# A change to a kernel

A Trainium2 kernel in raw Bass. Each change is traced through the code before it is run; then its result is given, and at the end why.

## The inputs

From the reference program:

~~~python
kernel_name = 'mk_gnn_ffn_d4_gnn_r8_38f386'
~~~

The reference program's inputs, by name, type and shape:

~~~text
x: float32 [6250, 256]
src: int32 [100000]
dst: int32 [100000]
edge_weight: float32 [100000]
L0_ffn_gate_w: float32 [256, 8]
L0_ffn_gate_b: float32 [8]
L0_ffn_w1: float32 [8, 256, 1024]
L0_ffn_b1: float32 [8, 1024]
L0_ffn_w2: float32 [8, 1024, 256]
L0_ffn_b2: float32 [8, 256]
L1_gnn_W: float32 [256, 256]
L1_gnn_a_left: float32 [8, 32]
L1_gnn_a_right: float32 [8, 32]
L1_ffn_weight: float32 [256, 256]
L1_ffn_bias: float32 [256]
L2_gnn_W: float32 [256, 256]
L2_gnn_b: float32 [256]
L2_gnn_bn_w: float32 [256]
L2_gnn_bn_b: float32 [256]
L2_ffn_gate_w: float32 [256, 8]
L2_ffn_gate_b: float32 [8]
L2_ffn_W1: float32 [8, 256, 512]
L2_ffn_b1: float32 [8, 512]
L2_ffn_W2: float32 [8, 512, 256]
L2_ffn_b2: float32 [8, 256]
L3_gnn_W_gcn: float32 [256, 64]
L3_gnn_b_gcn: float32 [64]
L3_gnn_g0: float32 [64]
L3_gnn_beta0: float32 [64]
L3_gnn_W1: float32 [64, 256]
L3_gnn_a_src1: float32 [4, 64]
L3_gnn_a_dst1: float32 [4, 64]
L3_gnn_b1: float32 [256]
L3_gnn_g1: float32 [256]
L3_gnn_beta1: float32 [256]
L3_gnn_W2: float32 [256, 256]
L3_gnn_a_src2: float32 [4, 64]
L3_gnn_a_dst2: float32 [4, 64]
L3_gnn_b2: float32 [256]
L3_gnn_g2: float32 [256]
L3_gnn_beta2: float32 [256]
L3_ffn_Wg: float32 [256, 8]
L3_ffn_bg: float32 [8]
L3_ffn_W1: float32 [8, 256, 512]
L3_ffn_b1: float32 [8, 512]
L3_ffn_W2: float32 [8, 512, 256]
L3_ffn_b2: float32 [8, 256]
~~~

## The kernel

This version passes the check below. Parts that the changes do not touch are left out, as marked.

~~~python
import numpy as np
import concourse.bass as bass
from concourse import mybir
from contextlib import ExitStack
F32 = mybir.dt.float32
BF16 = mybir.dt.bfloat16
I32 = mybir.dt.int32
ALU = mybir.AluOpType
ACT = mybir.ActivationFunctionType
AX = mybir.AxisListType
DVE, PE, ACTE, SPE = mybir.EngineType.DVE, mybir.EngineType.PE, mybir.EngineType.Activation, mybir.EngineType.SP
P = 128
N_NODES, D, N_EDGES = 6250, 256, 100000
NT = -(-N_NODES // P)
GROUP = 7
# ... lines 16 to 24 left out
BIG = 1e30
# ... lines 26 to 41 left out
    def sb(self, name, shape, dt=F32):
        return self.stack.enter_context(self.nc.sbuf_tensor(f"{self.name}_{name}", shape, dt))
    def ps(self, name, shape, dt=F32):
        return self.stack.enter_context(self.nc.psum_tensor(f"{self.name}_{name}", shape, dt))
    def sem(self, name):
        self.sems.append(self.nc.alloc_semaphore(f"{self.name}_{name}"))
        return self.sems[-1]
class Chain:
    def __init__(self, eng, sem, base=0):
        self.eng, self.sem, self.base, self.n = eng, sem, base, 0
    def do(self, ins, wait=True):
        ins.then_inc(self.sem, 1)
        self.n += 1
        if wait:
            self.eng.wait_ge(self.sem, self.base + self.n)
def by_two(eng, n, body):
    with eng.Fori(0, n // 2) as i:
        body(2 * i, 0)
        body(2 * i + 1, 1)
    if n % 2:
        body(n - 1, 0)
def dram_view(ap, offset, dims):
    return bass.AP(tensor=ap.tensor, offset=offset, ap=[list(d) for d in dims])
def registers(nc, engine, values, most, waited):
    if waited:
        _, loaded = nc.values_load_multi_w_load_instructions(values, engines=(engine,), min_val=0, max_val=most)
    else:
        _, loaded = nc.values_load_multi_w_load_instructions(values, engines=(engine,), min_val=0, max_val=most,
                                                             skip_runtime_bounds_check_because="the program has made them itself, in this range")
# ... lines 71 to 88 left out
            def _(dv):
                nc.vector.memset(g.x[:, NT - 1, :], 0.0).then_inc(pad, 1)
                dv.wait_ge(seq, 1)
                nc.vector.tensor_copy(g.iota[:, :], iota_i[:, :]).then_inc(placed, 1)
# ... lines 93 to 98 left out
        self.start, self.start_next, self.not_first, self.not_last, self.seen, self.seen_b, self.tmp = (
            ph.sb(n, [P, NC, J], BF16) for n in ("start", "start_next", "not_first", "not_last", "seen", "seen_b", "edge_tmp"))
# ... lines 101 to 103 left out
        self.more, self.more_to, self.more_from = ph.sb("more", [1, NC]), ph.sb("more_to", [1, NC]), ph.sb("more_from", [1, NC])
# ... lines 105 to 107 left out
        self.tri = ph.sb("tri", [NT, NT])
# ... lines 109 to 111 left out
        self.block, self.block_i, self.part_i, self.chunk_i = (
            ph.sb("block", [P, NT]), ph.sb("block_i", [P, NT], I32), ph.sb("part_i", [P, NT], I32), ph.sb("chunk_i", [P, NT], I32))
# ... lines 114 to 116 left out
        bank = ph.ps("p_edge", [P, 512])
# ... lines 118 to 164 left out
        V, n = self.nc.vector, self.BLOCKS
# ... lines 166 to 173 left out
        V, ch = self.nc.vector, Chain(dv, self.ops)
        self.ch = ch
# ... lines 176 to 185 left out
        V, ch, around = self.nc.vector, self.ch, self.around
# ... lines 187 to 199 left out
        V, ch = self.nc.vector, self.ch
# ... lines 201 to 214 left out
        V, ch = self.nc.vector, self.ch
# ... lines 216 to 224 left out
        ch.do(V.scalar_tensor_tensor(out=self.rest_of[:, :], in0=self.part_of[:, :], scalar=float(NC), in1=self.chunk_of[:, :], op0=ALU.mult, op1=ALU.add))
        V.tensor_copy(self.block_i[:, :], self.rest_of[:, :]).then_inc(self.listed, 1)
    def scans(self, dv):
        V, ch, g = self.nc.vector, self.ch, self.g
        flat = lambda t: t[:, :, :].rearrange("p c j -> p (c j)")
        seen, seen_b, tmp, not_first, not_last, start, start_next = (
            self.seen, self.seen_b, self.tmp, self.not_first, self.not_last, self.start, self.start_next)
# ... lines 232 to 237 left out
        ch.do(V.tensor_tensor_scan(flat(seen), flat(not_first), flat(start), 0.0, ALU.mult, ALU.max), wait=False)
# ... lines 239 to 245 left out
        V, ch, g = self.nc.vector, self.ch, self.g
        first_at, first_i, more, more_to, more_from = self.first_at, self.first_i, self.more, self.more_to, self.more_from
# ... lines 248 to 265 left out
        V = self.nc.vector
# ... lines 267 to 269 left out
        V, ch, g = self.nc.vector, self.ch, self.g
# ... lines 271 to 273 left out
        ch.do(V.tensor_reduce(out=self.rest_of[:, :], in_=self.found, axis=AX.X, op=ALU.add))
        ch.do(V.scalar_tensor_tensor(out=self.low[:, 0:NT], in0=self.block[:, :], scalar=float(J), in1=self.rest_of[:, :], op0=ALU.mult, op1=ALU.add))
# ... lines 276 to 283 left out
        ch.do(V.scalar_tensor_tensor(out=rest, in0=chunk, scalar=float(J), in1=rest, op0=ALU.mult, op1=ALU.add))
        ch.do(V.scalar_tensor_tensor(out=rest, in0=part, scalar=float((NC - 1) * J), in1=rest, op0=ALU.mult, op1=ALU.add))
# ... lines 286 to 288 left out
        ch.do(V.scalar_tensor_tensor(out=rest, in0=g.no_edges[:, :], scalar=2.0 * EP, in1=rest, op0=ALU.mult, op1=ALU.add))
        ch.do(V.tensor_copy(g.first_edge[:, :], rest))
    def count(self, pe, h):
        mm, n = self.nc.tensor.matmul, self.BLOCKS
# ... lines 293 to 299 left out
        mm = self.nc.tensor.matmul
# ... lines 301 to 305 left out
    def turn(self, pe):
        pe.wait_ge(self.hist_ready, 2)
        self.nc.tensor.transpose(self.p_below, self.below[:, :], self.g.ident[0:NT, 0:NT]).then_inc(self.below_done, 1)
# ... lines 309 to 313 left out
        mm, slide = self.nc.tensor.matmul, self.g.slide
# ... lines 315 to 321 left out
    sb = lambda n, s, d=F32: nc.keep.enter_context(nc.sbuf_tensor(n, s, d))
# ... lines 323 to 325 left out
    g.slide, g.ones, g.iota = sb("slide", [P, 3 * P]), sb("ones", [P, P]), sb("iota", [P, P])
    g.ident = g.slide[:, P:2 * P]
# ... lines 328 to 335 left out
    g.agg_wide = sb("agg", [P, NT + 1, D + 16])
# ... lines 337 to 342 left out
    g.filled = nc.alloc_semaphore("filled")
# ... lines 344 to 349 left out
        self.mean, self.var, self.std, self.gap, self.eps = (ph.sb(n, [P, NT]) for n in ("n_mean", "n_var", "n_std", "n_gap", "n_eps"))
        self.measured, self.ops, self.rooted = ph.sem("n_measured"), ph.sem("n_ops"), ph.sem("n_rooted")
    def tile(self, i):
        one = bass.ds(i, 1)
        flat = lambda t: t.rearrange("p a d -> p (a d)")
        self.nc.vector.bn_stats(flat(self.stats[:, one, :]), flat(self.g.x[:, one, :])).then_inc(self.measured, 1)
    def vector(self, dv):
        V, g = self.nc.vector, self.g
        stats, mean, var, std, gap = (t[:, :] if len(t.shape) == 2 else t for t in (self.stats, self.mean, self.var, self.std, self.gap))
        ch = Chain(dv, self.ops)
# ... lines 360 to 365 left out
        ch.do(V.scalar_tensor_tensor(out=gap, in0=gap, scalar=0.25, in1=gap, op0=ALU.mult, op1=ALU.mult))
        ch.do(V.scalar_tensor_tensor(out=var, in0=var, scalar=1.0 / D, in1=gap, op0=ALU.mult, op1=ALU.add))
        dv.wait_ge(self.rooted, 1)
        ch.do(V.reciprocal(g.rstd[:, :], std))
        ch.do(V.scalar_tensor_tensor(out=g.shift[:, :], in0=mean, scalar=-1.0, in1=g.rstd[:, :], op0=ALU.mult, op1=ALU.mult))
    def scalar(self, ac):
        ac.wait_ge(self.ops, 7)
        self.nc.scalar.activation(self.std[:, :], self.var[:, :], ACT.Sqrt, bias=self.eps[:, 0:1]).then_inc(self.rooted, 1)
class GroupNorms:
    def __init__(self, nc, g, ph, tag="g"):
        self.nc, self.g = nc, g
        self.stats = ph.sb(f"{tag}_stats", [P, NT, 6])
        self.mean, self.var, self.std, self.gap, self.eps = (ph.sb(f"{tag}_{n}", [P, NT]) for n in ("mean", "var", "std", "gap", "eps"))
        self.measured, self.varied, self.rooted, self.fitted = (ph.sem(f"{tag}_{n}") for n in ("measured", "varied", "rooted", "fitted"))
    def start(self, dv):
        self.first, self.second = Chain(dv, self.varied), Chain(dv, self.fitted)
        self.first.do(self.nc.vector.memset(self.eps[:, :], LN_EPS))
    def tile(self, i):
        self.nc.vector.bn_stats(self.stats[:, i, :], self.g.x[:, i, :]).then_inc(self.measured, 1)
    def spread(self, dv, n):
        V, of, do = self.nc.vector, slice(n * GROUP, (n + 1) * GROUP), self.first.do
        stats, mean, var, gap = self.stats[:, of, :], self.mean[:, of], self.var[:, of], self.gap[:, of]
# ... lines 388 to 391 left out
        do(V.tensor_scalar(mean, mean, 0.5, None, ALU.mult), wait=False)
        do(V.scalar_tensor_tensor(out=gap, in0=gap, scalar=0.25, in1=gap, op0=ALU.mult, op1=ALU.mult))
        do(V.scalar_tensor_tensor(out=var, in0=var, scalar=1.0 / D, in1=gap, op0=ALU.mult, op1=ALU.add))
    def root(self, ac, n):
        of = slice(n * GROUP, (n + 1) * GROUP)
        ac.wait_ge(self.varied, 1 + 6 * (n + 1))
        self.nc.scalar.activation(self.std[:, of], self.var[:, of], ACT.Sqrt, bias=self.eps[:, 0:1]).then_inc(self.rooted, 1)
    def fit(self, dv, n):
        V, g, of, do = self.nc.vector, self.g, slice(n * GROUP, (n + 1) * GROUP), self.second.do
        dv.wait_ge(self.rooted, n + 1)
        do(V.reciprocal(g.rstd[:, of], self.std[:, of]))
        do(V.scalar_tensor_tensor(out=g.shift[:, of], in0=self.mean[:, of], scalar=-1.0, in1=g.rstd[:, of], op0=ALU.mult, op1=ALU.mult))
    def wait_fit(self, eng, n):
        eng.wait_ge(self.fitted, 2 * (n + 1))
def normalised(nc, g, out, i):
    return nc.scalar.activation(out, g.x[:, bass.ds(i, 1), :].rearrange("p a d -> p (a d)"), ACT.Identity,
                                scale=g.rstd[:, bass.ds(i, 1)], bias=g.shift[:, bass.ds(i, 1)])
# ... lines 409 to 429 left out
        def normalise(i, s):
            ac.wait_ge(self.turned, i + 1)
            if self.from_x:
                normalised(nc, self.g, self.xn[:, s, :], i).then_inc(self.normal, 1)
            else:
                f = self.g.agg[:, bass.ds(i, 1), 0:self.kb * kp].rearrange("p a d -> p (a d)")
                nc.scalar.activation(self.xn[:, s, :], f, ACT.Identity).then_inc(self.normal, 1)
        def copy(i, s):
            ac.wait_ge(self.turned, i + 3)
            ac.wait_ge(self.multiplied, i + 1)
            nc.scalar.activation(self.xt[0:kp, s, :, :], self.p_x[s][0:kp, :, :], ACT.Identity).then_inc(self.copied, 1)
# ... lines 441 to 453 left out
        def multiply(i, s):
            pe.wait_ge(self.copied, i + 3)
            pe.wait_ge(self.taken, i + 1)
            for b in range(kb):
                last = nc.tensor.matmul(self.out[s][:, :], self.xt[0:kp, s, b, :], rhs[0:kp, b, :], start=(b == 0), stop=(b == kb - 1))
            last.then_inc(self.multiplied, 1)
# ... lines 460 to 485 left out
        def copy(i, s):
            ac.wait_ge(self.turned, i + 1)
            if i >= 2:
                ac.wait_ge(self.multiplied, i - 1)
            nc.scalar.activation(self.xt[:, s, :, :], self.p_x[s][:, :, :], ACT.Identity).then_inc(self.copied, 1)
            if behind is not None:
                behind(i)
# ... lines 493 to 495 left out
        def turn(i, s):
            pe.wait_ge(self.normal, i + 1)
            if i >= 2:
                pe.wait_ge(self.copied, i - 1)
            for b in range(2):
                last = nc.tensor.transpose(self.p_x[s][:, b, :], self.xn[:, s, b * P:(b + 1) * P], self.g.ident[:, :])
            last.then_inc(self.turned, 1)
        def multiply(i, s):
            pe.wait_ge(self.copied, i + 1)
            if i >= 2:
                pe.wait_ge(self.taken, i - 1)
            for b in range(2):
                last = nc.tensor.matmul(self.out[s][:, :], self.xt[:, s, b, :], rhs[:, b, :], start=(b == 0), stop=(b == 1))
            last.then_inc(self.multiplied, 1)
# ... lines 510 to 684 left out
                    def take(n, s):
                        room(n, s)
                        for u in range(GROUP):
                            take_tile(n, s, u)
                    in_groups(dv, take)
            @block.scalar
            def _(ac):
                prod.scalar(ac)
# ... lines 693 to 870 left out
                    def do(what, ins):
                        assert ATT[n.n] == what
                        n.do(ins)
# ... lines 874 to 920 left out
                def add(c, tile):
                    dv.wait_ge(shifted, c + 1)
                    for k in range(2):
                        into = g.agg_wide[:, bass.ds(tile + k, 1), 0:W].rearrange("p a w -> p (a w)")
                        V.tensor_tensor(into, into, p_out[k][:, 0:W], ALU.add).then_inc(added, 1)
                    dv.wait_ge(added, 2 * c + 4)
# ... lines 927 to 1122 left out
def linear_layer(nc, g, name, table, heads, eps, w, bias, rows):
    H, C, NG = heads, D // heads, NT // GROUP
    with Phase(nc, name) as ph:
# ... lines 1126 to 1138 left out
        with nc.Block() as block:
# ... lines 1140 to 1176 left out
            def _(dv):
# ... lines 1178 to 1196 left out
                def add(n):
                    x = g.x[:, of(n), :]
                    dv.wait_ge(own_added, n + 1)
                    V.tensor_tensor(x, x, g.agg[:, of(n), 0:D], ALU.add).then_inc(added, 1)
                    dv.wait_ge(added, n + 1)
# ... lines 1202 to 1221 left out
                for n in range(-1, NG + 1):
                    for u in range(GROUP):
                        if n + 1 < NG:
# ... lines 1225 to 1230 left out
                            if u >= 3:
                                for k in ((0, 1), (2, 3), (4, 5), (6,))[u - 3]:
                                    first.tile((n + 1) * GROUP + k)
# ... lines 1234 to 1244 left out
            def _(ac):
                def rows_of(i):
                    if i % GROUP == 0:
                        second.wait_fit(ac, i // GROUP)
                    normalised(nc, g, g.agg[:, i, 0:D], i).then_inc(made, 1)
# ... lines 1250 to 1260 left out
            def _(pe):
                pe.wait_ge(w_loaded, 16)
                for ob in range(2):
                    for ib in range(2):
                        nc.tensor.transpose(p_w[:, 2 * ob + ib, :], w_in[:, ob, ib * P:(ib + 1) * P], g.ident[:, :]).then_inc(turned, 1)
                pe.wait_ge(placed, 4)
# ... lines 1267 to 1313 stand in the diff
class TableWeights:
    def __init__(self, nc, g, ph, w, a_left, a_right, heads, KB, kp):
        self.nc, self.g, self.w, self.sides, self.H, self.KB, self.kp = nc, g, w, (a_left, a_right), heads, KB, kp
        H = heads
# ... lines 1318 to 1322 left out
        bank = ph.ps("p_wa", [P, 512])
# ... lines 1324 to 1334 left out
    def tensor(self, pe):
        nc, kp = self.nc, self.kp
        pe.wait_ge(self.w_loaded, 5 * 16)
        for ib in range(self.KB):
# ... lines 1339 to 1342 left out
            last.then_inc(self.wt, 1)
# ... lines 1344 to 1372 left out
def turned_norm(nc, g, name, kind, bias, gamma, beta, elu=False, heads=0, own_table=None, w=None, table_of=None, table=None, inject=None):
    BN_EPS, NB = 1e-5, 3
# ... lines 1375 to 1378 left out
    C = D // H if H else 0
# ... lines 1380 to 1692 left out
def gcn_table(nc, g, name, w, weights):
    F, NG = 64, NT // GROUP
# ... lines 1695 to 1716 left out
            def _(ac):
                nc.scalar.activation(std[:, :], g.deg[:, :], ACT.Sqrt, bias=g.ones[:, 0:1]).then_inc(rooted, 1)
                prod.scalar(ac)
            @block.tensor
            def _(pe):
                pe.wait_ge(loaded, 16)
                prod.tensor(pe, wsb)
            @block.vector
            def _(dv):
                dv.wait_ge(rooted, 1)
                nc.vector.reciprocal(g.dinv[:, :], std[:, :]).then_inc(ops, 1)
                dv.wait_ge(ops, 1)
                def take(i):
                    dv.wait_ge(prod.multiplied, i + 1)
                    nc.vector.tensor_scalar(g.agg[:, i, F:2 * F], prod.out[i % 2][:, :], g.dinv[:, i:i + 1], None, ALU.mult).then_inc(prod.taken, 1)
                feed.vector(dv, take)
# ... lines 1733 to 1749 left out
CAP = 977
ROOM = 1024
TILES = (2 * N_NODES + E * (P - 1)) // P
AHEAD = 4
OUT = 1000000.0
RW = D + 4
REGION = NP
ROWS = (E - 1) * REGION + TILES * P
BACK = 2 * NP
assert CAP == -(-5 * N_NODES // (4 * E)) and TILES % 2 == 1 and TILES * P > REGION
def pipeline(eng, n, stages, unroll=2, peeled=0, before=None):
# ... lines 1761 to 1771 left out
    with eng.Fori(0, turns) as r:
        if before:
            before(unroll * r + a, unroll)
        for u in range(unroll):
            for lead, f in stages:
# ... lines 1777 to 1797 stand in the diff
        em_i, em, region = ph.sb("em_i", [P, GROUP, E], I32), group("em"), group("region")
        mask = ph.sb("mask", [P, E, GROUP + 1])
        ids_i, ids = ph.sb("ids_i", [P, NT], I32), ph.sb("ids", [P, NT])
        valid, invalid = ph.sb("valid", [P, GROUP]), ph.sb("invalid", [P, GROUP])
# ... lines 1802 to 1832 stand in the diff
                G.iota(ids_i[:, :], [[P, NT]], base=0, channel_multiplier=1).then_inc(seq, 1)
                G.iota(em_i[:, :, :], [[0, GROUP], [1, E]], base=-E, channel_multiplier=0).then_inc(seq, 1)
                G.iota(who_i[:, :], [[1, 1]], base=0, channel_multiplier=1).then_inc(seq, 1)
                G.iota(at_i[:, :], [[1, TILES]], base=0, channel_multiplier=0).then_inc(seq, 1)
                G.memset(tri[:, :], 0.0).then_inc(tri_ready, 1)
# ... lines 1838 to 1905 stand in the diff
                    pe.wait_ge(copied, t + 1)
# ... lines 1907 to 1932 stand in the diff
                V = nc.vector
                ch = Chain(dv, ops)
                dv.wait_ge(seq, 4)
                ch.do(V.tensor_copy(ids[:, :], ids_i[:, :]))
                ch.do(V.tensor_copy(em[:, :, :], em_i[:, :, :]))
                ch.do(V.tensor_copy(who[:, :], who_i[:, :]))
                ch.do(V.tensor_scalar(region[:, :, :], em[:, :, :], float(E), float(REGION), ALU.add, ALU.mult))
                ch.do(V.memset(mask[:, :, :], 1.0))
                ch.do(V.memset(mask[:, :, 0:1], 0.0))
                ch.do(V.memset(cnt[:, 0, :, 0:1], 0.0))
# ... lines 1943 to 2002 stand in the diff
                RT = ROOM // P
                ch.do(V.tensor_scalar(count[:, :], count[:, :], float(CAP), None, ALU.min))
                ch.do(V.tensor_scalar(te[:, 0:RT], at[:, 0:RT], float(P), who[:, 0:1], ALU.mult, ALU.add))
                pen = g.pen[:, 0:E * RT].rearrange("p (e t) -> p e t", e=E)
                ch.do(V.tensor_tensor(pen, te[:, 0:RT].unsqueeze(1).to_broadcast([P, E, RT]), count[:, :].unsqueeze(2).to_broadcast([P, E, RT]), ALU.is_ge))
                ch.do(V.tensor_scalar(g.pen[:, 0:E * RT], g.pen[:, 0:E * RT], OUT, None, ALU.mult))
def front_by_tile(nc, g, name, w, bias, softmax, prefetch):
    K, NG, NR, NV = 2, NT // GROUP, 8, 2
    with Phase(nc, name) as ph:
        wsb, gb = ph.sb("wsb", [P, 2, E]), ph.sb("gb", [P, E])
        xt = ph.sb("xt", [P, 2, 2, P])
        p_x = [ph.ps(f"p_x{s}", [P, 2, P]) for s in range(2)]
        p_log = [ph.ps(f"p_log{s}", [P, GROUP, E]) for s in range(2)]
        p_pos = [ph.ps(f"p_pos{s}", [P, E, GROUP]) for s in range(2)]
        p_tot, p_inv = ph.ps("p_tot", [P, E]), ph.ps("p_inv", [P, 2, TILES])
        score = ph.sb("score", [P, NT, E])
        best, best2, total, gap = (ph.sb(n, [P, NT]) for n in ("best", "best2", "total", "gap"))
        group = lambda n: ph.sb(n, [P, GROUP, E])
        first, second, later, eq, em = (group(n) for n in ("first", "second", "later", "eq", "em"))
        cnt, pre = ph.sb("cnt", [P, 2, E, GROUP + 1]), ph.sb("pre", [P, 2, E, GROUP + 1])
        em_i, mask = ph.sb("em_i", [P, GROUP, E], I32), ph.sb("mask", [P, E, GROUP + 1])
        valid, who_i, who = ph.sb("valid", [P, GROUP]), ph.sb("who_i", [P, 1], I32), ph.sb("who", [P, 1])
# ... lines 2025 to 2027 left out
        row = ph.sb("row", [P, NR, D])
# ... lines 2029 to 2031 left out
        spare = g.agg_wide[:, :, :].rearrange("p t w -> p (t w)")
        end = (NT + 1) * (D + 16)
        at, ind, te, rem, low = (spare[:, end - (k + 1) * TILES:end - k * TILES] for k in range(5))
        count, tiles, bases, more = (ph.sb(n, [P, E]) for n in ("count", "tiles", "bases", "more"))
        count_i = ph.sb("count_i", [P, E], I32)
        tri = ph.sb("tri", [P, P])
        loaded, seq, tri_ready, ops = (ph.sem(n) for n in ("loaded", "seq", "tri_ready", "ops"))
        normal, turned, copied, multiplied, taken, chosen, counted, ranked = (
            ph.sem(n) for n in ("normal", "turned", "copied", "multiplied", "taken", "chosen", "counted", "ranked"))
# ... lines 2041 to 2078 left out
                def normalise(t):
                    if t >= NR:
                        ac.wait_ge(kept[t % NR], 16 * (t // NR))
                        ac.wait_ge(turned, t - NR + 1)
                    normalised(nc, g, row[:, t % NR, :], t).then_inc(normal, 1)
                def copy(t):
                    ac.wait_ge(turned, t + 1)
                    if t >= 2:
                        ac.wait_ge(multiplied, t - 1)
                    nc.scalar.activation(xt[:, t % 2, :, :], p_x[t % 2][:, :, :], ACT.Identity).then_inc(copied, 1)
# ... lines 2089 to 2256 left out
class RoomWeights:
    def __init__(self, nc, own, w1, b1, w2, b2):
# ... lines 2259 to 2264 left out
        self.w_in = [nc.alloc_semaphore(f"e0_w_in{s}") for s in range(2)]
# ... lines 2266 to 2276 left out
class TileWeights:
    def __init__(self, nc, g, own, w1, b1, w2, b2):
# ... lines 2279 to 2283 left out
        F = self.F
# ... lines 2285 to 2441 left out
                def copy(e, s, t):
                    ac.wait_ge(turned, RT * e + t + 1)
                    if not starting(e):
                        ac.wait_ge(up, NU * e - NU + 2)
                    ac.nop(nofuse=True)
                    nc.scalar.activation(xt[s][:, :, t * P:(t + 1) * P], p_x[t % 2][:, :, :], ACT.Identity).then_inc(copied, 1)
# ... lines 2448 to 2521 left out
def experts_by_tile(nc, g, name, wt):
    F, HB = wt.F, wt.HB
# ... lines 2524 to 2549 left out
            def _(sp):
                sp.dma_start(b2s[:, :, :].rearrange("p e f -> p (e f)"), wt.b2.rearrange("(o e) f -> o (e f)", o=1).to_broadcast([P, E * D])).then_inc(b2_in, 16)
# ... lines 2552 to 2576 left out
                def turn(i, s, at):
                    pe.wait_ge(x_in[s], uses(i, s))
                    pe.wait_ge(copied, i + 1)
                    for k in range(2):
                        last = nc.tensor.transpose(p_x[s % 2][:, k, :], xin[:, s, k * P:(k + 1) * P], g.ident[:, :])
                    last.then_inc(turned, 1)
# ... lines 2583 to 2622 left out
                def copy(i, s, at):
                    dv.wait_ge(turned, i + 3)
                    dv.wait_ge(up, i + 1)
                    nc.vector.tensor_copy(xt[:, s % 2, :, :], p_x[s % 2][:, :, :]).then_inc(copied, 1)
# ... lines 2627 to 2632 left out
def combine(nc, g, name, weights, measured=False, out=None):
    K, NG, NB = len(weights), NT // GROUP, 3
    with Phase(nc, name) as ph:
# ... lines 2636 to 2641 left out
        with nc.Block() as block:
# ... lines 2643 to 2662 left out
            def _(dv):
                V = nc.vector
                done = 0
                for n in range(NG):
                    dv.wait_ge(got[n % NB], 16 * K * (n // NB + 1))
                    for k in range(K):
                        if plain:
# ... lines 2670 to 2672 left out
                            V.tensor_tensor(x, x, row[:, n % NB, k, :, :], ALU.add).then_inc(used, 1)
                            done += 1
                        else:
                            for u in range(GROUP):
# ... lines 2677 to 2680 left out
                                V.scalar_tensor_tensor(out=x, in0=row[:, n % NB, k, u, :], scalar=weights[k][:, i:i + 1], in1=x, op0=ALU.mult, op1=ALU.add).then_inc(used, 1)
                                done += 1
                    if measured:
                        dv.wait_ge(used, done)
                        for u in range(GROUP):
                            norms.tile(n * GROUP + u)
# ... lines 2687 to 2689 left out
def setup4(nc, g):
    sb = lambda n, s, d=F32: nc.keep.enter_context(nc.sbuf_tensor(n, s, d))
    dr = lambda n, s, d=F32: nc.dram_tensor(n, s, d, kind="Internal").ap()
    g.weight1, g.weight2 = sb("weight1", [P, NT]), sb("weight2", [P, NT])
    g.pen, g.token, g.goes = sb("pen", [P, TILES]), sb("token", [P, TILES], I32), sb("goes", [P, TILES], I32)
    g.tile_expert = sb("tile_expert", [1, AHEAD + TILES + AHEAD], I32)
    g.expert_rows, g.back, g.rows = dr("expert_rows", [ROWS, RW]), dr("back", [BACK, D]), dr("rows", [NP, D])
# ... lines 2697 to 2703 stand in the diff
def top2_ffn(nc, g, gw, gb, w1, b1, w2, b2, softmax, out=None):
    with ExitStack() as own:
        wt = TileWeights(nc, g, own, w1, b1, w2, b2)
        front_by_tile(nc, g, "r2", gw, gb, softmax, wt.load)
        experts_by_tile(nc, g, "e2", wt)
    if out is not None:
        combine(nc, g, "c2", [None, None], False, out)
TP = EP // P
# ... lines 2712 to 2722 left out
LG = 7
# ... lines 2724 to 2732 left out
def rotations(nc, g):
    with Phase(nc, "rot") as ph:
        spare = g.agg_wide[:, :, :].rearrange("p t w -> p (t w)")
# ... lines 2736 to 2806 left out
        with nc.Block() as block:
# ... lines 2808 to 3193 left out
            def _(pe):
# ... lines 3195 to 3213 left out
                with pe.Fori(0, n) as b:
# ... lines 3215 to 3221 left out
                    for k in range(LEVELS):
                        pe.wait_ge(powered, LEVELS * b + k + 1)
                        now = powers[k % 2]
                        if k < LEVELS - 1:
                            mm(p_l[(k + 1) % 2][:, 0:P], now[:, 1, :], now[:, 0, :], start=True, stop=True)
                            mm(p_l[(k + 1) % 2][:, P:2 * P], now[:, 0, :], now[:, 1, :], start=True, stop=True).then_inc(squared, 1)
                        pe.wait_ge(so, at + (T_MADE if k == 0 else LEVEL + k))
                        mm(p_t[:, 0:D], now[:, 1, :], t[:, :], start=True, stop=True).then_inc(applied, 1)
# ... lines 3230 to 3238 left out
                    for h in range(2):
                        mm(p_m[h][:, 0:D + 1], writes[:, h * P:(h + 1) * P], x[:, :], start=True, stop=True).then_inc(spread, 1)
# ... lines 3241 to 3245 left out
                mm(p_x[:, 0:D], top_row[:, :], m[:, 1, :], start=True, stop=True).then_inc(topped, 1)
                pe.wait_ge(fo, 12)
                for c in range(2):
                    for h in range(2):
                        last_one = nc.tensor.transpose(p_t[:, (2 * c + h) * P:(2 * c + h + 1) * P], m[:, h, c * P:(c + 1) * P], g.ident[:, :])
                last_one.then_inc(m_turned, 1)
def l0_gnn(nc, g):
    with ExitStack() as own:
# ... lines 3254 to 3263 stand in the diff
    setup4(nc, g)
    constants(nc, g)
    l0_gnn(nc, g)
    l0_ffn(nc, g, a)
# ... lines 3268 to 3288 left out
~~~

## The check

Each version is built for the chip and then run in the instruction-level simulator with its race detector on. The run must end, and the outputs must be finite and agree with the reference within bounds. A version can fail by a data race, a semaphore race, a deadlock, NaN or inf, wrong values, a read of memory that it has not written, or a refusal by the build. The simulator fills memory that was never written with NaN and refuses most reads of bytes that still belong to an earlier tile. The race detector takes semaphore waits and drains, with what follows from them, as order. Queue order serves between TensorE's matmuls and transposes, except in the row-tile case below; on another engine it does not order a compute instruction's write after an earlier compute instruction's read, whatever the distance. It also counts as data races, when nothing orders them, two engines on one PSUM bank and 32-partition quadrant, reads included; two matmuls from different row tiles of one tiling mode into one bank and quadrant; and two Pool instructions in which different Q7 cores both read or both write the same 16 partitions, the cores being counted from each operand's start partition. A wait on an engine's compute instruction covers its earlier compute instructions. Most reads of SBUF or PSUM bytes last written under another tensor's name are refused, padding included.

## Change 1, to the kernel above

~~~diff
--- before.py
+++ after.py
@@ -1267,47 +1267,6 @@
                 prod.tensor(pe, wt)
 def tile_of(t, i, n):
     return t[:, bass.ds(i, 1), 0:n].rearrange("p a d -> p (a d)")
-def x_plus_product(nc, g, name, rhs, bias=None):
-    with Phase(nc, name) as ph:
-        prod = Products(nc, g, ph, 2, P, D, True)
-        norms = Norms(nc, g, ph)
-        wide = ph.sb("wide", [P, D])
-        loaded, biased = ph.sem("loaded"), ph.sem("biased")
-        with nc.Block() as block:
-            @block.sync
-            def _(sp):
-                if bias is not None:
-                    sp.dma_start(wide[:, :], bias.rearrange("(o n) -> o n", o=1).to_broadcast([P, D])).then_inc(loaded, 16)
-            @block.scalar
-            def _(ac):
-                prod.scalar(ac)
-                norms.scalar(ac)
-            @block.tensor
-            def _(pe):
-                prod.tensor(pe, rhs)
-            @block.gpsimd
-            def _(gp):
-                if bias is not None:
-                    gp.wait_ge(loaded, 16)
-                    def add(i, s):
-                        x = tile_of(g.x, i, D)
-                        gp.wait_ge(prod.normal, i + 3)
-                        gp.nop(nofuse=True)
-                        nc.gpsimd.tensor_tensor(x, x, wide[:, :], ALU.add).then_inc(biased, 1)
-                    by_two(gp, NT, add)
-            @block.vector
-            def _(dv):
-                nc.vector.sem_inc(prod.taken, 2)
-                def take(i, s):
-                    x = tile_of(g.x, i, D)
-                    dv.wait_ge(prod.multiplied, i + 3)
-                    if bias is not None:
-                        dv.wait_ge(biased, i + 1)
-                    nc.vector.tensor_tensor(x, x, prod.out[s][:, :], ALU.add).then_inc(prod.taken, 1)
-                    dv.wait_ge(prod.taken, i + 3)
-                    norms.tile(i)
-                by_two(dv, NT, take)
-                norms.vector(dv)
 QT = 4
 NQ = -(-NT // QT)
 QW = QT * P
@@ -1777,21 +1736,22 @@
                 f(unroll * r + (a + u + lead), (a + u + lead) % unroll, u + lead)
     for t in range(a + unroll * turns, n - min(leads)):
         step(t)
-def front(nc, g, name, w, bias, top2, softmax, prefetch, room_known=None):
-    K, NG = 1 + top2, NT // GROUP
-    NB = 5 if top2 else NG
+def product_front(nc, g, name, rhs, w, bias, prefetch, room_known):
+    NG, LAG = NT // GROUP, 12
     with Phase(nc, name) as ph:
+        xn, xt = ph.sb("xn", [P, 2, D]), ph.sb("xt", [P, 2, 2, P])
         wsb, gb = ph.sb("wsb", [P, 2, E]), ph.sb("gb", [P, E])
-        xt = ph.sb("xt", [P, 2, 2, P])
-        p_x = [ph.ps(f"p_x{s}", [P, 2, P]) for s in range(2)]
+        rt = ph.sb("rt", [P, 2, 2, P])
+        p_x, p_r = ph.ps("p_x", [P, 2, P]), ph.ps("p_r", [P, 2, P])
+        out = [ph.ps(f"out{s}", [P, D]) for s in range(2)]
         p_log = [ph.ps(f"p_log{s}", [P, GROUP, E]) for s in range(2)]
-        p_pos = [ph.ps(f"p_pos{s}", [P, E, GROUP]) for s in range(2)]
-        p_tot = ph.ps("p_tot", [P, E])
+        p_pos, p_tot = ph.ps("p_pos", [P, E, GROUP]), ph.ps("p_tot", [P, E])
         score = ph.sb("score", [P, NT, E])
-        best, best2, total, gap = (ph.sb(n, [P, NT]) for n in ("best", "best2", "total", "gap"))
-        put = ph.sb("put", [P, K, NT], I32)
+        best, total = ph.sb("best", [P, NT]), ph.sb("total", [P, NT])
+        put = ph.sb("put", [P, NT], I32)
         group = lambda n: ph.sb(n, [P, GROUP, E])
-        first, second, later, eq, tmp, place, over = (group(n) for n in ("first", "second", "later", "eq", "tmp", "place", "over"))
+        eq, place, over = (group(n) for n in ("eq", "place", "over"))
+        first, tmp = ph.sb("first", [P, 2, GROUP, E]), ph.sb("tmp", [P, 2, GROUP, E])
         pick, slot = ph.sb("pick", [P, GROUP]), ph.sb("slot", [P, GROUP])
         cnt = ph.sb("cnt", [P, 2, E, GROUP + 1])
         pre = ph.sb("pre", [P, 2, E, GROUP + 1])
@@ -1802,31 +1762,34 @@
         who_i, who = ph.sb("who_i", [P, 1], I32), ph.sb("who", [P, 1])
         spare = g.agg_wide[:, :, :].rearrange("p t w -> p (t w)")
         end = (NT + 1) * (D + 16)
-        assert NT * RW + 5 * TILES <= end
-        row = ph.sb("row", [P, NB, GROUP, RW]) if top2 else spare[:, 0:NT * RW].rearrange("p (n u w) -> p n u w", n=NG, u=GROUP)
-        at, ind, te, tr, rem = (spare[:, end - (k + 1) * TILES:end - k * TILES] for k in range(5))
+        assert NT * RW + 2 * D + 2 * TILES <= end
+        row = spare[:, 0:NT * RW].rearrange("p (n u w) -> p n u w", n=NG, u=GROUP)
+        at, te = (spare[:, end - (k + 1) * TILES:end - k * TILES] for k in range(2))
         at_i = ph.sb("at_i", [P, TILES], I32)
-        count, tiles, bases, grow, more = (ph.sb(n, [P, E]) for n in ("count", "tiles", "bases", "grow", "more"))
-        count_i = ph.sb("count_i", [P, E], I32)
+        count = ph.sb("count", [P, E])
         tri = ph.sb("tri", [P, P])
+        norms = GroupNorms(nc, g, ph)
         loaded, seq, tri_ready, ops = (ph.sem(n) for n in ("loaded", "seq", "tri_ready", "ops"))
+        fed, fed_turned, fed_copied, summed, added = (ph.sem(n) for n in ("fed", "fed_turned", "fed_copied", "summed", "added"))
         normal, named, turned, copied, multiplied, taken = (
             ph.sem(n) for n in ("normal", "named", "turned", "copied", "multiplied", "taken"))
         chosen, counted, put_ready, weighed, exped, less = (ph.sem(n) for n in ("chosen", "counted", "put_ready", "weighed", "exped", "less"))
-        scattered = [ph.sem(f"scattered{s}") for s in range(NB)]
+        scattered = ph.sem("scattered")
         by_tile = lambda t: t.rearrange("p e t -> p t e")
         flat = lambda t: t.rearrange("p e t -> p (e t)")
         over_e = lambda t: t.unsqueeze(2).to_broadcast([P, GROUP, E])
         tiles_of = lambda n: slice(n * GROUP, (n + 1) * GROUP)
-        weigh_early = softmax and not top2
-        assert top2 or weigh_early
         put_w = D + 2
+        STEPS = NT + LAG
+        ending = lambda t, after: (t - after) % GROUP == GROUP - 1 and 0 <= t - after < NT
+        group_of = lambda t, after: (t - after) // GROUP
+        CHOOSE, COUNT, PLACE = LAG + 1, LAG + 3, LAG + 4
         with nc.Block() as block:
             @block.sync
             def _(sp):
                 sp.dma_start(wsb[:, :, :], w.rearrange("(b p) n -> p b n", p=P)).then_inc(loaded, 16)
                 sp.dma_start(gb[:, :], bias.rearrange("(o n) -> o n", o=1).to_broadcast([P, E])).then_inc(loaded, 16)
-                prefetch(sp, lambda n: sp.wait_ge(put_ready, K * n))
+                prefetch(sp, lambda n: sp.wait_ge(put_ready, n))
             @block.gpsimd
             def _(gp):
                 G = nc.gpsimd
@@ -1838,68 +1801,81 @@
                 gp.wait_ge(tri_ready, 1)
                 G.affine_select(out=tri[:, :], in_=tri[:, :], compare_op=ALU.is_ge, fill=1.0,
                                 base=0, pattern=[[-1, P]], channel_multiplier=1).then_inc(tri_ready, 1)
-                if room_known:
-                    room_known(gp)
+                room_known(gp)
                 for n in range(NG):
                     gp.wait_ge(named, n + 1)
                     gp.wait_ge(normal, GROUP * (n + 1))
-                    if weigh_early:
-                        gp.wait_ge(weighed, n + 1)
-                    for k in range(K):
-                        gp.wait_ge(put_ready, K * n + k + 1)
-                        for u in range(GROUP):
-                            t = n * GROUP + u
-                            gp.indirect_dma_start(g.expert_rows, bass.IndirectOffsetOnAxis(put[:, k, t:t + 1], 0), row[:, n % NB, u, 0:put_w], None,
-                                                  bounds_check=ROWS - 1, oob_is_err=False).then_inc(scattered[n % NB], 16)
-                for s in range(NB):
-                    gp.wait_ge(scattered[s], 16 * K * GROUP * len(range(s, NG, NB)))
+                    gp.wait_ge(weighed, n + 1)
+                    gp.wait_ge(put_ready, n + 1)
+                    for u in range(GROUP):
+                        t = n * GROUP + u
+                        gp.indirect_dma_start(g.expert_rows, bass.IndirectOffsetOnAxis(put[:, t:t + 1], 0), row[:, n, u, 0:put_w], None,
+                                              bounds_check=ROWS - 1, oob_is_err=False).then_inc(scattered, 16)
+                gp.wait_ge(scattered, 16 * NT)
             @block.scalar
             def _(ac):
+                def feed(t):
+                    if t >= 2:
+                        ac.wait_ge(fed_turned, t - 1)
+                    normalised(nc, g, xn[:, t % 2, :], t).then_inc(fed, 1)
+                def copy_fed(t):
+                    ac.wait_ge(fed_turned, t + 1)
+                    if t >= 2:
+                        ac.wait_ge(summed, t - 1)
+                    nc.scalar.activation(xt[:, t % 2, :, :], p_x[:, :, :], ACT.Identity).then_inc(fed_copied, 1)
                 def normalise(t):
                     n, u = divmod(t, GROUP)
-                    if u == 0 and n >= NB:
-                        ac.wait_ge(scattered[n % NB], 16 * K * GROUP * (n // NB))
-                    normalised(nc, g, row[:, n % NB, u, 0:D], t).then_inc(normal, 1)
+                    if u == 0:
+                        norms.wait_fit(ac, n)
+                    normalised(nc, g, row[:, n, u, 0:D], t).then_inc(normal, 1)
                 def name_rows(n):
                     if n == 0:
                         ac.wait_ge(ops, 1)
-                    nc.scalar.activation(row[:, n % NB, :, D:D + 1].rearrange("p t a -> p (t a)"), ids[:, tiles_of(n)], ACT.Identity).then_inc(named, 1)
-                def copy(t):
-                    ac.wait_ge(turned, t + 1)
-                    if t >= 2:
-                        ac.wait_ge(multiplied, t - 1)
-                    nc.scalar.activation(xt[:, t % 2, :, :], p_x[t % 2][:, :, :], ACT.Identity).then_inc(copied, 1)
+                    nc.scalar.activation(row[:, n, :, D:D + 1].rearrange("p t a -> p (t a)"), ids[:, tiles_of(n)], ACT.Identity).then_inc(named, 1)
                 def exps(n):
                     ac.wait_ge(less, n + 1)
-                    nc.scalar.activation(tmp[:, :, :], tmp[:, :, :], ACT.Exp).then_inc(exped, 1)
-                if room_known:
-                    room_known(ac)
-                normalise(0)
-                for t in range(NT):
+                    nc.scalar.activation(tmp[:, n % 2, :, :], tmp[:, n % 2, :, :], ACT.Exp).then_inc(exped, 1)
+                room_known(ac)
+                feed(0)
+                feed(1)
+                copy_fed(0)
+                for t in range(STEPS + 6):
+                    if t + 2 < NT:
+                        feed(t + 2)
+                    if 0 <= t - LAG + 2 < NT:
+                        normalise(t - LAG + 2)
+                        if (t - LAG + 2) % GROUP == 0:
+                            name_rows((t - LAG + 2) // GROUP)
                     if t + 1 < NT:
-                        normalise(t + 1)
-                    copy(t)
-                    n, u = divmod(t, GROUP)
-                    if u == 0:
-                        name_rows(n)
-                    if weigh_early and u == 1 and n >= 1:
-                        exps(n - 1)
-                if weigh_early:
-                    exps(NG - 1)
-                if softmax and top2:
-                    ac.wait_ge(less, 1)
-                    nc.scalar.activation(score[:, :, :], score[:, :, :], ACT.Exp).then_inc(exped, 1)
-                    nc.scalar.activation(gap[:, :], gap[:, :], ACT.Exp).then_inc(exped, 1)
+                        copy_fed(t + 1)
+                    if ending(t, CHOOSE + 1):
+                        exps(group_of(t, CHOOSE + 1))
+                    if ending(t, 1):
+                        norms.root(ac, group_of(t, 1))
             @block.tensor
             def _(pe):
                 mm = nc.tensor.matmul
+                def turn_fed(t):
+                    pe.wait_ge(fed, t + 1)
+                    if t >= 1:
+                        pe.wait_ge(fed_copied, t)
+                    for k in range(2):
+                        last = nc.tensor.transpose(p_x[:, k, :], xn[:, t % 2, k * P:(k + 1) * P], g.ident[:, :])
+                    last.then_inc(fed_turned, 1)
+                def product(t):
+                    pe.wait_ge(fed_copied, t + 1)
+                    if t >= 2:
+                        pe.wait_ge(added, t - 1)
+                    for k in range(2):
+                        last = mm(out[t % 2][:, :], xt[:, t % 2, k, :], rhs[:, k, :], start=(k == 0), stop=(k == 1))
+                    last.then_inc(summed, 1)
                 def turn(t):
                     n, u = divmod(t, GROUP)
                     pe.wait_ge(normal, t + 1)
-                    if t >= 2:
-                        pe.wait_ge(copied, t - 1)
+                    if t >= 1:
+                        pe.wait_ge(copied, t)
                     for k in range(2):
-                        last = nc.tensor.transpose(p_x[t % 2][:, k, :], row[:, n % NB, u, k * P:(k + 1) * P], g.ident[:, :])
+                        last = nc.tensor.transpose(p_r[:, k, :], row[:, n, u, k * P:(k + 1) * P], g.ident[:, :])
                     last.then_inc(turned, 1)
                 def multiply(t):
                     n, u = divmod(t, GROUP)
@@ -1907,26 +1883,29 @@
                     if u == 0 and n >= 2:
                         pe.wait_ge(taken, n - 1)
                     for k in range(2):
-                        last = mm(p_log[n % 2][:, u, :], xt[:, t % 2, k, :], wsb[:, k, :], start=(k == 0), stop=(k == 1))
+                        last = mm(p_log[n % 2][:, u, :], rt[:, t % 2, k, :], wsb[:, k, :], start=(k == 0), stop=(k == 1))
                     last.then_inc(multiplied, 1)
                 def positions(n):
                     s = n % 2
                     pe.wait_ge(chosen, n + 1)
-                    if n >= 2:
-                        pe.wait_ge(put_ready, K * (n - 1))
-                    mm(p_pos[s][:, :, :], tri[:, :], cnt[:, s, :, 1:GROUP + 1], start=True, stop=False)
-                    mm(p_pos[s][:, :, :], g.ones[:, :], pre[:, s, :, 0:GROUP], start=False, stop=True).then_inc(counted, 1)
+                    if n >= 1:
+                        pe.wait_ge(put_ready, n)
+                    mm(p_pos[:, :, :], tri[:, :], cnt[:, s, :, 1:GROUP + 1], start=True, stop=False)
+                    mm(p_pos[:, :, :], g.ones[:, :], pre[:, s, :, 0:GROUP], start=False, stop=True).then_inc(counted, 1)
+                turn_fed(0)
                 pe.wait_ge(loaded, 32)
                 pe.wait_ge(tri_ready, 2)
-                turn(0)
-                for t in range(NT):
+                for t in range(STEPS + 6):
                     if t + 1 < NT:
-                        turn(t + 1)
-                    multiply(t)
-                    n, u = divmod(t, GROUP)
-                    if u == 3 and n >= 1:
-                        positions(n - 1)
-                positions(NG - 1)
+                        turn_fed(t + 1)
+                    if t < NT:
+                        product(t)
+                    if 0 <= t - LAG + 1 < NT:
+                        turn(t - LAG + 1)
+                    if 0 <= t - LAG < NT:
+                        multiply(t - LAG)
+                    if ending(t, COUNT):
+                        positions(group_of(t, COUNT))
                 mm(p_tot[:, :], g.ones[:, :], pre[:, (NG - 1) % 2, :, GROUP], start=True, stop=True).then_inc(counted, 1)
             @block.vector
             def _(dv):
@@ -1943,60 +1922,70 @@
                 ch.do(V.memset(valid[:, :], 1.0))
                 ch.do(V.tensor_scalar(valid[:, GROUP - 1:GROUP], who[:, :], float(LAST), None, ALU.is_lt))
                 ch.do(V.tensor_scalar(invalid[:, :], valid[:, :], -OUT, OUT, ALU.mult, ALU.add))
+                norms.start(dv)
                 dv.wait_ge(loaded, 32)
-                def pick_first(out, scores, peak, last):
-                    ch.do(V.tensor_reduce(out=peak, in_=scores, axis=AX.X, op=ALU.max))
-                    ch.do(V.tensor_tensor(eq[:, :, :], scores, over_e(peak), ALU.is_equal))
-                    ch.do(V.tensor_tensor(eq[:, :, :], eq[:, :, :], em[:, :, :], ALU.mult))
-                    ch.do(V.tensor_reduce(out=pick[:, :], in_=eq[:, :, :], axis=AX.X, op=ALU.min))
-                    ch.do(V.tensor_tensor(out, em[:, :, :], over_e(pick[:, :]), ALU.is_equal))
-                    if last:
-                        ch.do(V.tensor_tensor(out, out, over_e(valid[:, :]), ALU.mult))
-                for n in range(NG):
+                def take(t):
+                    x = g.x[:, t, :]
+                    dv.wait_ge(summed, t + 1)
+                    V.tensor_tensor(x, x, out[t % 2][:, :], ALU.add).then_inc(added, 1)
+                    dv.wait_ge(added, t + 1)
+                    norms.tile(t)
+                def copy(t):
+                    dv.wait_ge(turned, t + 1)
+                    if t >= 2:
+                        dv.wait_ge(multiplied, t - 1)
+                    V.tensor_copy(rt[:, t % 2, :, :], p_r[:, :, :]).then_inc(copied, 1)
+                def choose(n):
                     s, last, gs = n % 2, n == NG - 1, tiles_of(n)
-                    sc = score[:, gs, :]
-                    both = by_tile(cnt[:, s, :, 1:GROUP + 1])
+                    sc, one = score[:, gs, :], first[:, s, :, :]
                     dv.wait_ge(multiplied, GROUP * (n + 1))
                     V.tensor_tensor(sc, p_log[s][:, :, :], gb[:, :].unsqueeze(1).to_broadcast([P, GROUP, E]), ALU.add).then_inc(taken, 1)
                     dv.wait_ge(taken, n + 1)
-                    pick_first(first[:, :, :], sc, best[:, gs], last)
-                    if top2:
-                        if n >= NB:
-                            dv.wait_ge(scattered[n % NB], 16 * K * GROUP * (n // NB))
-                        ch.do(V.tensor_copy(row[:, n % NB, :, D + 1:D + 2].rearrange("p t a -> p (t a)"), pick[:, :]))
-                        ch.do(V.scalar_tensor_tensor(out=later[:, :, :], in0=first[:, :, :], scalar=-BIG, in1=sc, op0=ALU.mult, op1=ALU.add))
-                        pick_first(second[:, :, :], later[:, :, :], best2[:, gs], last)
-                        ch.do(V.tensor_tensor(both, first[:, :, :], second[:, :, :], ALU.add))
-                    else:
-                        ch.do(V.tensor_copy(both, first[:, :, :]))
+                    ch.do(V.tensor_reduce(out=best[:, gs], in_=sc, axis=AX.X, op=ALU.max))
+                    ch.do(V.tensor_tensor(eq[:, :, :], sc, over_e(best[:, gs]), ALU.is_equal))
+                    ch.do(V.tensor_tensor(eq[:, :, :], eq[:, :, :], em[:, :, :], ALU.mult))
+                    ch.do(V.tensor_reduce(out=pick[:, :], in_=eq[:, :, :], axis=AX.X, op=ALU.min))
+                    ch.do(V.tensor_tensor(one, em[:, :, :], over_e(pick[:, :]), ALU.is_equal))
+                    if last:
+                        ch.do(V.tensor_tensor(one, one, over_e(valid[:, :]), ALU.mult))
+                    ch.do(V.tensor_copy(by_tile(cnt[:, s, :, 1:GROUP + 1]), one))
                     V.tensor_tensor_scan(flat(pre[:, s, :, :]), flat(mask[:, :, :]), flat(cnt[:, s, :, :]), 0.0, ALU.mult, ALU.add).then_inc(chosen, 1)
                     dv.wait_ge(chosen, n + 1)
+                    if n >= 1:
+                        dv.wait_ge(counted, n)
                     ch.do(V.tensor_copy(cnt[:, 1 - s, :, 0:1], pre[:, s, :, GROUP:GROUP + 1]))
-                    if weigh_early:
-                        if n >= 1:
-                            dv.wait_ge(weighed, n)
-                        V.tensor_tensor(tmp[:, :, :], sc, over_e(best[:, gs]), ALU.subtract).then_inc(less, 1)
+                    if n >= 2:
+                        dv.wait_ge(weighed, n - 1)
+                    V.tensor_tensor(tmp[:, s, :, :], sc, over_e(best[:, gs]), ALU.subtract).then_inc(less, 1)
+                def put_group(n):
+                    s, last, gs = n % 2, n == NG - 1, tiles_of(n)
                     dv.wait_ge(counted, n + 1)
-                    where = by_tile(p_pos[s][:, :, :])
-                    if not top2:
-                        ch.do(V.tensor_scalar(over[:, :, :], where, CAP - 0.5, OUT, ALU.is_ge, ALU.mult))
+                    where = by_tile(p_pos[:, :, :])
+                    ch.do(V.tensor_scalar(over[:, :, :], where, CAP - 0.5, OUT, ALU.is_ge, ALU.mult))
                     ch.do(V.tensor_tensor(place[:, :, :], where, region[:, :, :], ALU.add))
-                    if not top2:
-                        ch.do(V.tensor_tensor(place[:, :, :], place[:, :, :], over[:, :, :], ALU.add))
-                    for k, chosen_one in enumerate((first, second)[:K]):
-                        ch.do(V.tensor_tensor(eq[:, :, :], chosen_one[:, :, :], place[:, :, :], ALU.mult))
-                        ch.do(V.tensor_reduce(out=slot[:, :], in_=eq[:, :, :], axis=AX.X, op=ALU.add))
-                        if last:
-                            ch.do(V.tensor_tensor(slot[:, :], slot[:, :], invalid[:, :], ALU.add))
-                        V.tensor_copy(put[:, k, gs], slot[:, :]).then_inc(put_ready, 1)
-                        dv.wait_ge(put_ready, K * n + k + 1)
-                    if weigh_early:
-                        dv.wait_ge(exped, n + 1)
-                        ch.do(V.tensor_reduce(out=total[:, gs], in_=tmp[:, :, :], axis=AX.X, op=ALU.add))
-                        V.reciprocal(row[:, n % NB, :, D + 1:D + 2].rearrange("p t a -> p (t a)"), total[:, gs]).then_inc(weighed, 1)
-                if softmax and top2:
-                    ch.do(V.tensor_tensor(gap[:, :], best2[:, :], best[:, :], ALU.subtract))
-                    V.tensor_tensor(score[:, :, :], score[:, :, :], best[:, :].unsqueeze(2).to_broadcast([P, NT, E]), ALU.subtract).then_inc(less, 1)
+                    ch.do(V.tensor_tensor(place[:, :, :], place[:, :, :], over[:, :, :], ALU.add))
+                    ch.do(V.tensor_tensor(eq[:, :, :], first[:, s, :, :], place[:, :, :], ALU.mult))
+                    ch.do(V.tensor_reduce(out=slot[:, :], in_=eq[:, :, :], axis=AX.X, op=ALU.add))
+                    if last:
+                        ch.do(V.tensor_tensor(slot[:, :], slot[:, :], invalid[:, :], ALU.add))
+                    V.tensor_copy(put[:, gs], slot[:, :]).then_inc(put_ready, 1)
+                    dv.wait_ge(put_ready, n + 1)
+                    dv.wait_ge(exped, n + 1)
+                    ch.do(V.tensor_reduce(out=total[:, gs], in_=tmp[:, s, :, :], axis=AX.X, op=ALU.add))
+                    V.reciprocal(row[:, n, :, D + 1:D + 2].rearrange("p t a -> p (t a)"), total[:, gs]).then_inc(weighed, 1)
+                for t in range(STEPS + 6):
+                    if 0 <= t - LAG < NT:
+                        copy(t - LAG)
+                    if t < NT:
+                        take(t)
+                    if ending(t, 0):
+                        norms.spread(dv, group_of(t, 0))
+                    if ending(t, 2):
+                        norms.fit(dv, group_of(t, 2))
+                    if ending(t, CHOOSE):
+                        choose(group_of(t, CHOOSE))
+                    if ending(t, PLACE):
+                        put_group(group_of(t, PLACE))
                 dv.wait_ge(counted, NG + 1)
                 ch.do(V.tensor_copy(count[:, :], p_tot[:, :]))
                 ch.do(V.tensor_copy(at, at_i[:, :]))
@@ -2697,7 +2686,7 @@
 def l0_ffn(nc, g, a):
     with ExitStack() as own:
         wt = RoomWeights(nc, own, *(a["L0_ffn_" + n] for n in ("w1", "b1", "w2", "b2")))
-        front(nc, g, "r0", a["L0_ffn_gate_w"], a["L0_ffn_gate_b"], False, True, wt.first_two, lambda gp: gp.wait_ge(g.filled, 16 * g.fills))
+        product_front(nc, g, "r0", g.mt, a["L0_ffn_gate_w"], a["L0_ffn_gate_b"], wt.first_two, lambda eng: eng.wait_ge(g.filled, 16 * g.fills))
         nc.clear_and_free_semaphores([g.filled])
         nc.all_engine_barrier()
         experts_by_room(nc, g, "e0", wt)
@@ -3254,10 +3243,9 @@
         sb = lambda n, s, d=F32: own.enter_context(nc.sbuf_tensor(n, s, d))
         dr = lambda n, s, d=F32: nc.dram_tensor(n, s, d, kind="Internal").ap()
         g.w_dram = g.a["edge_weight"]
-        g.mt = sb("mt", [P, 2, D])
+        g.mt = g.agg_wide[:, :, :].rearrange("p t w -> p (t w)")[:, NT * RW:NT * RW + 2 * D].rearrange("p (k d) -> p k d", k=2)
         g.late_records, g.steps = dr("late_records", [P * (TP + 2), 4]), dr("steps", [EP + UB, 2 * VAR])
         rotations(nc, g)
-        x_plus_product(nc, g, "l0g", g.mt[:, :, 0:D])
 def gnn_ffn_stack(nc, a, out):
     g = setup(nc, a, out)
     setup3(nc, g)
~~~

### Trace

1. The hunks, in order.
- Hunk 1 deletes `x_plus_product`, with its `Products`, `Norms` and semaphores.
- Hunk 2 renames `front` to `product_front`, LAG = 12. New SBUF `xn`, `rt`. PSUM `p_x`, `p_r`, `p_pos` single, `out` and `p_log` double, `p_tot`. `first` and `tmp` get two slots.
- Hunk 3 puts `row` always in `spare`, adds `GroupNorms`, semaphores `fed`, `fed_turned`, `fed_copied`, `summed`, `added` and one `scattered`. CHOOSE, COUNT, PLACE = 13, 15, 16.
- Hunk 4 changes the GpSimd scatter to one pick. ScalarE gains `feed`, `copy_fed`, `norms.root` and loses `copy`. TensorE gains `turn_fed`, `product`.
- Hunk 5 changes `multiply` to read `rt`, `positions` to wait `put_ready >= n`, and adds a step loop.
- Hunk 6 gives VectorE `take`, `copy`, `choose`, `put_group` and a step loop.
- Hunk 7 changes the call. Hunk 8 makes `g.mt` a view of `agg_wide` and drops the deleted call.

2. Numbers. NT = 49, NG = 7, loops run t = 0..66. `TILES` with E = 8 (CAP 977 = ceil(31250/32)) is (12500+1016)//128 = 105. `end` = 50·272 = 13600. The assert reads 12740+512+210 = 13462 ≤ 13600. `row` is [0,12740), `mt` [12740,13252), `te` and `at` [13390,13600), all disjoint. PSUM holds 2+2+2+2 = 8 tensors, each at most 1 KiB per partition. The Trainium skill, "PSUM — Partial Sum Buffer", gives 8 banks of 2 KiB, so the count fits exactly. The lines of `rotations` that use `spare` and write `g.mt` are left out.

3. Product pipeline. `feed(t)` rewrites `xn[t%2]` after `fed_turned >= t-1`, the last reader being `turn_fed(t-2)`. `turn_fed(t)` rewrites the single `p_x` after `fed_copied >= t`, which is `copy_fed(t-1)`. `copy_fed(t)` waits `summed >= t-1` for `xt`. `product(t)` waits `added >= t-1` for `out`. Can `take(t)` overwrite `g.x[t]` before `feed(t)` reads it? The chain `fed`, `fed_turned`, `fed_copied`, `summed >= t+1` closes it.

4. `g.rstd` and `g.shift`. `feed` reads the old values and `fit(n)` overwrites group n. `ending(t,2)` puts `fit(n)` at step 7n+8, after `take(7n+6)` waited `summed >= 7n+7`, which follows `feed(7n+6)`. Feeds of group n+1 touch other columns. `normalise(7n)` runs at ScalarE step 7n+10 behind `wait_fit`, `fitted >= 2(n+1)`, which also carries `added`. `root(n)` at step 7n+7 waits `varied >= 1+6(n+1)`. The middle of `spread` is left out.

5. Norm deadlock? `spread(0)` is at VectorE step 6 after `take(6)`, which needs `product(6)`, which needs `copy_fed(6)` at ScalarE step 5. That precedes `root(0)` at step 7. `fit(0)` at step 8 follows `take(8)`, which needs `copy_fed(8)`, issued in ScalarE step 7 ahead of `root(0)`. `normalise(0)` at step 10 finds `fit(0)` reachable. No cycle forms.

6. Gate pipeline. `turn(j)` is at TensorE step j+11, `normalise(j)` at ScalarE step j+10, `copy(j)` at VectorE step j+12, `multiply(j)` at TensorE step j+12. In TensorE step t, `turn(t-11)` waits `copied >= t-11`, that is `copy(t-12)`, first in VectorE step t. That copy needs only `turn(t-12)` from step t-1 and `multiplied >= t-13`. `take(t)` needs `product(t)`, issued ahead of `turn(t-11)`. `p_r` and `rt` are each guarded both ways.

7. Group timing. `choose(n)` is at step 7n+19, `exps(n)` at 7n+20, `positions(n)` at 7n+21, `put_group(n)` at 7n+22. For n = 6 these are 61, 62, 63, 64, all below 67. `choose(0)` needs `multiply(6)` from step 18. `exps(0)` stalls ScalarE at the end of step 20, and `choose(0)` at step 19 needs `copy_fed(19)` from step 18. `put_group(0)` follows `take(22)`, needing `copy_fed(22)` at step 21, after `exps(0)`. `multiply(14)` at step 26 waits `taken >= 1`, met at step 19. Final `counted` is 8 = NG+1. Every wait can be met.

8. `cnt` and `pre`. The write `cnt[:, s, :, 1:]` and `pre[:, s]` in `choose(n)` follow `positions(n-2)`, since `put_group(n-2)` waited `counted >= n-1` earlier. The carry into `cnt[:, 1-s, :, 0:1]` waits `counted >= n`, and its last VectorE reader, the scan of n-1, was waited through `chosen`. `p_pos` is rewritten after `put_ready >= n`, which covers both earlier PSUM reads. The `p_tot` matmul reads `pre[:, 0]` after `chosen >= 7`.

9. Same-engine reuse on VectorE. `eq`, `pick`, `place`, `over` and `first` go through `ch.do`, which waits. `slot` is read by `V.tensor_copy(put[:, gs], slot)`, followed by `wait_ge(put_ready, n + 1)`. `tmp[s]` is rewritten after `weighed >= n-1`. `exps(n)` waits `less`, and the reduce waits `exped`. Only `exped` orders `tmp`, and it does so transitively from `less`. These close.

10. `norms.tile(t)` reads `g.x[t]` after `added >= t+1`. `spread` reads `stats`, with its wait on `measured` in the lines left out. Is `g.x` written again in the phase? No printed line does so.

11. Writes into `row`. ScalarE writes columns 0:256 and column 256, VectorE column 257, in separate bytes. The scatter waits `named`, `normal`, `weighed`, `put_ready`. `name_rows(0)` waits `ops >= 1` for `ids`. `room_known(ac)` precedes every ScalarE write. The reciprocal into `row` follows `normal` through `turned`, `copied`, `multiplied`. Does `scattered` race? It has 49 increments of 16 and one wait at 784, the full total, so no partial count meets it.

12. `product` reads `rhs = g.mt` with no `room_known` on TensorE. It waits `fed_copied`, from ScalarE after `room_known(ac)`, so any fill counted by `g.filled` is ordered before it. Whether that fill writes over [12740,13252) of `agg_wide` cannot be seen, since the lines incrementing `g.filled` are left out. The `mt` offset starts exactly at `NT * RW`, clear of `row`. `at` and `te` are written only after the loop.

13. Values. The old phase computed x += norm(x)·mt with `bias=None`, then the norms over all tiles. The new one does the same per tile and per group of 7. The positions use `tri` on `cnt` plus `ones` on `pre[:, s, :, 0:GROUP]` as before. `start=True` on `p_log` column u clears bits of the bank, but each two-matmul group finishes before the next opens. Engines are legal: GpSimd touches no PSUM, and each VectorE instruction has one PSUM input. `put_group` reads `first[:, s]`, not rewritten until `choose(n+2)`.

14. Semaphore waits. Each new semaphore has one incrementing engine in program order, and `loaded` is waited at the full 32. ScalarE table order mixes `Sqrt` and `Exp`. The Trainium skill, "ScalarE: Activation LUTs", says the compiler back end places a table load before each activation needing one.

15. Weighing. No printed line shows a race, cycle or unwritten read. The riskiest new accesses are the single-buffered `p_x` and `p_r`, closed by `pe.wait_ge(fed_copied, t)` and `pe.wait_ge(copied, t)`, and the in-place rewrite of `g.rstd`, closed by `dv.wait_ge(summed, t + 1)`. The open points are unseen: `rotations` using `spare` beside the new `mt`, and bank placement of eight PSUM tensors. The forecast is a pass.

Verdict before the run: it passes the check (chance of passing: 66 in 100).

### Result

The version passed the check. It also gave the right result on a Trainium2 chip.

## Why change 1 passed

A near version failed with a data race:

~~~text
PsumBankConflict: PSUM bank conflict (core 0): DVE READ(r0_1744_p_log) and the earlier PE WRITE(r0_1744_p_log) both use PSUM bank 6, partitions 0-31, and nothing orders them: the earlier instruction is PE instruction #356 and engine DVE is only synchronized with PE instructions through #352.
Prior Instruction I-2504 :  PE Matmult out=[dt.float32@r0_1744_p_log_set+56:[[232, 128], [1, 8]]] in=[dt.float32@r0_1744_wsb_set+8:[[16, 128], [1, 8]], dt.float32@r0_1744_rt_set+384:[[512, 128], [1, 128]]] start_tensor_calc=False stop_tensor_calc=True tile_size=(128, 128) tile_position=(0, 0)  update:S[r0_1744_multiplied]++1
[cut]
~~~

From that version to this one (the hunks that bear on the fault; 3 others are left out):

~~~diff
--- before.py
+++ after.py
@@ -1743,11 +1743,8 @@
         wsb, gb = ph.sb("wsb", [P, 2, E]), ph.sb("gb", [P, E])
         rt = ph.sb("rt", [P, 2, 2, P])
-        p_x = [ph.ps(f"p_x{s}", [P, 2, P]) for s in range(2)]
-        p_r = [ph.ps(f"p_r{s}", [P, 2, P]) for s in range(2)]
+        p_x, p_r = ph.ps("p_x", [P, 2, P]), ph.ps("p_r", [P, 2, P])
         out = [ph.ps(f"out{s}", [P, D]) for s in range(2)]
-        bank = ph.ps("p_log", [P, 4 * GROUP * E + E])
-        p_log = [bank[:, s * GROUP * E:(s + 1) * GROUP * E].rearrange("p (t e) -> p t e", e=E) for s in range(2)]
-        p_pos = [bank[:, (2 + s) * GROUP * E:(3 + s) * GROUP * E].rearrange("p (e t) -> p e t", e=E) for s in range(2)]
-        p_tot = bank[:, 4 * GROUP * E:4 * GROUP * E + E]
+        p_log = [ph.ps(f"p_log{s}", [P, GROUP, E]) for s in range(2)]
+        p_pos, p_tot = ph.ps("p_pos", [P, E, GROUP]), ph.ps("p_tot", [P, E])
         score = ph.sb("score", [P, NT, E])
         best, total = ph.sb("best", [P, NT]), ph.sb("total", [P, NT])
@@ -1861,8 +1858,8 @@
                 def turn_fed(t):
                     pe.wait_ge(fed, t + 1)
-                    if t >= 2:
-                        pe.wait_ge(fed_copied, t - 1)
+                    if t >= 1:
+                        pe.wait_ge(fed_copied, t)
                     for k in range(2):
-                        last = nc.tensor.transpose(p_x[t % 2][:, k, :], xn[:, t % 2, k * P:(k + 1) * P], g.ident[:, :])
+                        last = nc.tensor.transpose(p_x[:, k, :], xn[:, t % 2, k * P:(k + 1) * P], g.ident[:, :])
                     last.then_inc(fed_turned, 1)
                 def product(t):
@@ -1876,8 +1873,8 @@
                     n, u = divmod(t, GROUP)
                     pe.wait_ge(normal, t + 1)
-                    if t >= 2:
-                        pe.wait_ge(copied, t - 1)
+                    if t >= 1:
+                        pe.wait_ge(copied, t)
                     for k in range(2):
-                        last = nc.tensor.transpose(p_r[t % 2][:, k, :], row[:, n, u, k * P:(k + 1) * P], g.ident[:, :])
+                        last = nc.tensor.transpose(p_r[:, k, :], row[:, n, u, k * P:(k + 1) * P], g.ident[:, :])
                     last.then_inc(turned, 1)
                 def multiply(t):
@@ -1892,8 +1889,8 @@
                     s = n % 2
                     pe.wait_ge(chosen, n + 1)
-                    if n >= 2:
-                        pe.wait_ge(put_ready, n - 1)
-                    mm(p_pos[s][:, :, :], tri[:, :], cnt[:, s, :, 1:GROUP + 1], start=True, stop=False)
-                    mm(p_pos[s][:, :, :], g.ones[:, :], pre[:, s, :, 0:GROUP], start=False, stop=True).then_inc(counted, 1)
+                    if n >= 1:
+                        pe.wait_ge(put_ready, n)
+                    mm(p_pos[:, :, :], tri[:, :], cnt[:, s, :, 1:GROUP + 1], start=True, stop=False)
+                    mm(p_pos[:, :, :], g.ones[:, :], pre[:, s, :, 0:GROUP], start=False, stop=True).then_inc(counted, 1)
                 turn_fed(0)
                 pe.wait_ge(loaded, 32)
~~~

The likeliest break was PSUM placement. The Trainium skill, "PSUM — Partial Sum Buffer", states that two engines on one bank and quadrant collide even at different columns, so the guard goes by bank, not address. The check counts this as a data race.

The near version double-buffered `p_x` and `p_r`. With `out` that made six tensors, so both `p_log` slots, `p_pos` and `p_tot` were cut from one `bank = ph.ps("p_log", [P, 4 * GROUP * E + E])`, 232 columns, the row step in the message. The write I-2504 at offset 56 = `GROUP * E` is slot 1, column u = 0, with `rt` at 384 (slot 1, k = 1): the closing matmul of `multiply`, likely for tile 7. The reader is likely the add in `choose(0)` on slot 0. Its own wait is `multiplied >= GROUP * (n + 1)`, which is 7 and does not cover tile 7. With the step loops as printed, the latest TensorE work VectorE has waited on is `product(19)`, through `summed >= 20` in `take(19)`. The two transposes of `turn(8)` and the two matmuls of `multiply(7)` follow it, which fits the gap from #352 to #356.

The passing version keeps that wait but allocates `p_log = [ph.ps(f"p_log{s}", [P, GROUP, E]) for s in range(2)]`, so the slots are separate tensors. Making `p_x`, `p_r` and `p_pos` single holds the total at eight. `pe.wait_ge(fed_copied, t)`, `pe.wait_ge(copied, t)` and `pe.wait_ge(put_ready, n)` order their reuse.

The trace in hindsight. Steps 2, 3, 6 and 8 decided it: eight tensors for eight banks, and waits on each single buffer. The trace never stated that `choose(n)` reads `p_log` while `multiply` writes the other slot, safe only in separate banks.

Step 9 is false in "Only `exped` orders `tmp`": `less` and `weighed >= n - 1` order it too. Step 14 is false for `scattered`: DMA completions increment it, not one engine in program order, and it is safe because the only wait is for the full 784, as step 11 says.

Step 2 inferred E = 8, which the message's 232 confirms, and guessed one bank per tensor. Steps 4, 10, 12 and 13 rested on left-out lines (`spread`, `g.filled`, the old `Norms`). The pass and the chip result settle bank placement, the use of `spare` by `rotations` and the fills, for these inputs.

To carry over. When a fused phase adds PSUM tensors, count them against the eight banks, and check that slots TensorE writes while another engine reads the sibling slot lie in different banks. A buffer made single to fit needs its writer to wait on the reader of the previous trip.
